# A change to a kernel

A Trainium2 kernel in raw Bass. Each change is traced through the code before it is run; then its result is given, and at the end why.

## The kernel

This version passes the check below. Parts that the changes do not touch are left out, as marked.

~~~python
from contextlib import ExitStack, contextmanager
import numpy as np
import concourse.bass as bass
from concourse import mybir
P = 128
D = 128
B, T = 8, 512
NT = B * T // P
QT = T // P
EPS = 1e-5
ALU = mybir.AluOpType
ACT = mybir.ActivationFunctionType
# ... lines 13 to 15 left out
I32 = mybir.dt.int32
class Phase:
    def __init__(self, nc, ctx, name, tail):
        self.nc, self.ctx, self.name, self.sems, self.tail = nc, ctx, name, [], tail
    def sb(self, name, shape, dt=F32):
        return self.ctx.enter_context(self.nc.sbuf_tensor(f"{self.name}_{name}", shape, dt))
    def ps(self, name, shape, dt=F32):
        return self.ctx.enter_context(self.nc.psum_tensor(f"{self.name}_{name}", shape, dt))
    def sem(self, name):
        s = self.ctx.enter_context(self.nc.semaphore(f"{self.name}_{name}"))
        self.sems.append(s)
        return s
@contextmanager
def phase(nc, name):
    with ExitStack() as ctx:
        p = Phase(nc, ctx, name, None)
        yield p
        nums = sorted(s.num for s in p.sems)
        if nums:
            with nc.Block() as block:
                @block.gpsimd
                def _(pool):
                    starts = [n for n in nums if n - 1 not in nums]
                    for a in starts:
                        pool.sem_clear(range(a, next(n for n in range(a, a + len(nums) + 1) if n not in nums)))
# ... lines 41 to 46 left out
        self.eng, self.sem, self.per, self.k = eng, sem, per, 0
# ... lines 48 to 59 left out
def norm_phase(nc, R, name, combine, ahead, second=None, store=None):
# ... lines 61 to 74 left out
        flat = lambda a, n: a[:, n * QT:(n + 1) * QT, :].rearrange("p a d -> p (a d)")
# ... lines 76 to 79 left out
            def _(sp):
                ahead(sp)
            @block.gpsimd
            def _(pool):
                nc.gpsimd.memset(half[:, :], -0.5).then_inc(s_half, 1)
                pool.wait_ge(s_half, 1)
                for n in range(B + 1):
                    if n < B:
                        pool.wait_ge(s_var, n + 1)
                        nc.gpsimd.tensor_tensor(rs[:, n], ve[:, n], half[:, :], ALU.pow).then_inc(s_rs, 1)
                    if second and n:
                        pool.wait_ge(s_var2, n)
                        nc.gpsimd.tensor_tensor(rs2[:, n - 1], ve2[:, n - 1], half[:, :], ALU.pow).then_inc(s_rs2, 1)
# ... lines 93 to 207 left out
NH, DH = 16, 8
# ... lines 209 to 222 left out
        self.s_c, self.s_ce, self.s_mk = p.sem("c"), p.sem("ce"), p.sem("mk")
        self.s_in = [p.sem(f"in{u}") for u in range(self.NB)]
# ... lines 225 to 238 left out
def project_phase(nc, R, name, M2, early, parts, vtok, arr, qscale=False, mean=None):
    w, bias, extra, s_w = early
# ... lines 241 to 245 left out
        ps = p.ps("ps", [P, 2, T])
# ... lines 247 to 252 left out
        s_put = [p.sem(f"put{k}") for k in range(4)]
# ... lines 254 to 267 left out
        NBODY = B // 2
# ... lines 269 to 374 left out
def attend_phase(nc, R, name, maps, arr, vtok, heads, lamb=None, negmax=None, aside=None):
    N = B * NH
    UN = 4
    GH = UN // maps
# ... lines 379 to 383 left out
    IT = UN * QT
# ... lines 385 to 394 left out
    PER = NP2 // QT
    with phase(nc, name) as p:
        qs, ks, gains, mb, s_in = arr.qs, arr.ks, arr.gains, arr.mb, arr.s_in
# ... lines 398 to 421 left out
        s_st = p.sem("st")
# ... lines 423 to 672 left out
def outproj_phase(nc, R, name, heads, early, mask=None):
    w, extra, s_w, loads = early
# ... lines 675 to 686 left out
        s_eps, s_c, s_sq, s_var, s_rs, s_h, s_t, s_hT, s_y, s_out = (
            p.sem(k) for k in ("eps", "c", "sq", "var", "rs", "h", "t", "hT", "y", "out"))
# ... lines 689 to 802 left out
def layer0_attention(nc, R, t, early, out):
    with ExitStack() as ctx:
        keep = lambda name, shape: ctx.enter_context(nc.sbuf_tensor(name, shape, F32))
# ... lines 806 to 813 left out
def logits_phase(nc, R, name, early, NE, lg, xT=None, func=ACT.Copy):
    xT = R.xnT if xT is None else xT
    w, b, s_w = early
# ... lines 817 to 819 left out
        pt = p.ps("pt", [P, 2, T])
        s_l, s_lT, s_t, s_lg = p.sem("l"), p.sem("lT"), p.sem("t"), p.sem("lg")
        NBODY = B // 2
# ... lines 823 to 856 left out
def top2_phase(nc, R, name, lg, NE, lower, wts, normalise, capacity=None, constants=None):
# ... lines 858 to 865 left out
        s_c, s_sub, s_exp, s_sel, s_cnt = p.sem("c"), p.sem("sub"), p.sem("exp"), p.sem("sel"), p.sem("cnt")
# ... lines 867 to 871 left out
            one = p.sb("one", [P, NT])
# ... lines 873 to 877 left out
            def _(sp):
                sp.dma_start(lo[:, :], lower).then_inc(s_c, 16)
                if capacity:
                    sp.dma_start(tri[:, 0], constants["upto"]).then_inc(s_c, 16)
                    sp.dma_start(tri[:, 1], constants["ones"]).then_inc(s_c, 16)
            @block.scalar
            def _(act):
                act.wait_ge(s_sub, 1)
                nc.scalar.activation(pr[:, :, :], pr[:, :, :], ACT.Exp).then_inc(s_exp, 1)
            if capacity:
                @block.tensor
                def _(pe):
                    pe.wait_ge(s_c, 48)
                    pe.wait_ge(s_sel, 1)
                    flat = rank[:, :, :].rearrange("p t e -> p (t e)")
                    nc.tensor.matmul(pc[:, 0, :NT * NE], tri[:, 0], flat, start=True, stop=True)
                    nc.tensor.matmul(pc[:, 1, :NT * NE], tri[:, 1], flat, start=True, stop=True).then_inc(s_cnt, 1)
# ... lines 895 to 932 left out
def turn_weights_phase(nc, R, name, wts, NE, wT, b2=None):
    with phase(nc, name) as p:
        st = p.sb("st", [P, 2, QT, NE])
        wt = p.sb("wt", [NE, 2, T])
        b = p.sb("b", [NE, D]) if b2 is not None else None
        pt = p.ps("pt", [P, 2, T])
        pf = p.ps("pf", [P, 2, T])
        s_b, s_st, s_t, s_wt, s_f, s_out = p.sem("b"), p.sem("st"), p.sem("t"), p.sem("wt"), p.sem("f"), p.sem("out")
        NBODY = B // 2
# ... lines 942 to 944 left out
                def _(sp):
                    sp.dma_start(b[:, :], b2).then_inc(s_b, 16)
# ... lines 947 to 966 left out
            def _(act):
                def body(i, first, last):
                    at = At(act, i)
                    for u in range(2):
                        act.wait_ge(s_t, at(2, u + 1))
                        if b2 is not None:
                            if not first:
                                act.wait_ge(s_f, at(2, u - 1))
                            nc.scalar.activation(wt[:, u], pt[:NE, u], ACT.Copy).then_inc(s_wt, 1)
                        else:
                            nc.scalar.activation(wT[:NE, bass.ds((i * 2 + u) * T, T)], pt[:NE, u], ACT.Copy).then_inc(s_wt, 1)
                run_bodies(act, NBODY, body)
# ... lines 979 to 1000 left out
def experts_phase(nc, R, name, NE, w1, b1, w2, wts, U=4):
    with phase(nc, name) as p:
# ... lines 1003 to 1011 left out
        s_w = [p.sem("w0"), p.sem("w1")]
        s_bs = p.sem("bs")
        s_up = p.sem("up")
        s_h = p.sem("h")
        s_o = p.sem("o")
        s_f = p.sem("f")
        NBODY = NE // 2
        IT = 2 * B
        with nc.Block() as block:
            @block.sync
            def _(sp):
                sp.dma_start(bb[:, :, :], b1).then_inc(s_b, 16)
                def body(i, first, last):
                    at = At(sp, i)
                    for v in range(2):
                        e = i * 2 + v
                        if not first:
                            sp.wait_ge(s_o, at(IT, B * (v - 1)))
                        sp.dma_start(a1[:, v].rearrange("p u f -> p (u f)"), w1[bass.ds(e, 1), :, :].rearrange("o p f -> (o p) f")).then_inc(s_w[v], 16)
                        sp.dma_start(a2[:, v].rearrange("p u f -> p (u f)"), w2[bass.ds(e, 1), :, :].rearrange("o p f -> (o p) f")).then_inc(s_w[v], 16)
                run_bodies(sp, NBODY, body)
            @block.gpsimd
            def _(pool):
                pool.wait_ge(s_b, 16)
                def body(i, first, last):
                    at = At(pool, i)
                    for v in range(2):
                        if not first:
                            pool.wait_ge(s_h, at(IT * U, B * U * (v - 1)))
                        nc.gpsimd.tensor_copy(bs[:, v], bb[:, bass.ds(i * 2 + v, 1), :].rearrange("p o u -> p (o u)")).then_inc(s_bs, 1)
                run_bodies(pool, NBODY, body)
            @block.tensor
            def _(pe):
                def body(i, first, last):
                    at = At(pe, i)
                    def up(k):
# ... lines 1048 to 1072 left out
            def _(act):
                def body(i, first, last):
                    at = At(act, i)
                    for g in range(IT):
                        v = g // B
                        if g % B == 0:
                            act.wait_ge(s_bs, at(2, v + 1))
                        for u in range(U):
                            k = g * U + u
                            act.wait_ge(s_up, at(IT * U, k + 1))
                            nc.scalar.activation(h[:, u % 2], ph[:, u % 2], ACT.Relu, bias=bs[:, v, u:u + 1]).then_inc(s_h, 1)
                run_bodies(act, NBODY, body)
            @block.vector
            def _(dve):
                def body(i, first, last):
                    at = At(dve, i)
                    for g in range(IT):
                        v, b = divmod(g, B)
                        dve.drain()
                        nc.vector.tensor_copy(ws[:, g % 2], wts[:, b * QT:(b + 1) * QT, bass.ds(i * 2 + v, 1)])
                        dve.drain()
                        dve.wait_ge(s_o, at(IT, g + 1))
# ... lines 1095 to 1098 left out
                        ins.then_inc(s_f, 1)
                run_bodies(dve, NBODY, body)
def layer0_gate(nc, R, t, early):
    with ExitStack() as ctx:
        lg = ctx.enter_context(nc.sbuf_tensor("lg0", [P, NT, 4], F32))
# ... lines 1104 to 1106 left out
        with phase(nc, "half0") as p:
            with nc.Block() as block:
                @block.vector
                def _(dve):
# ... lines 1111 to 1117 stand in the diff
        sp_ = p.sb("sp", [P, QT, N])
        sT = p.sb("sT", [P, T])
        m8 = p.sb("m8", [P, 8])
        mk = p.sb("mk", [P, T])
# ... lines 1122 to 1129 stand in the diff
                    ins = nc.vector.scalar_tensor_tensor(
                        out=sp_[:, q].rearrange("p (b h) -> p b h", h=NH),
                        in0=total[:, :, :].rearrange("p (b q) h -> p b q h", q=QT)[:, :, q],
                        scalar=-scale / T, in1=negmax[:, :].rearrange("p (b h q) -> p b h q", h=NH, q=QT)[:, :, :, q],
                        op0=ALU.mult, op1=ALU.subtract)
                ins.then_inc(s_sp, 1)
                dve.wait_ge(s_t, 1)
                nc.vector.tensor_copy(sT[:, :], pT[:, :])
                dve.drain()
                full, more = divmod(count, 8)
# ... lines 1140 to 1149 left out
                nc.vector.tensor_copy(mask[:, :, :].rearrange("p q n -> p (q n)"), pM[:, :])
            @block.tensor
            def _(pe):
                pe.wait_ge(s_sp, 1)
# ... lines 1154 to 1159 stand in the diff
                ins.then_inc(s_m, 1)
def layer1_attention(nc, R, t, early, out, sc, consts, s_in, comb, cT):
    with ExitStack() as ctx:
        keep = lambda name, shape: ctx.enter_context(nc.sbuf_tensor(name, shape, F32))
        heads = keep("heads1", [P, B * NH * QT, DH])
        vtok = keep("v1", [P, B * NH, QT, DH + 1])
        negmax = keep("negmax", [P, B * NH * QT])
        total = keep("total", [P, B * QT, NH])
        mask = keep("mask1", [P, QT, B * NH])
        parts = nc.dram_tensor("parts1", (2, B * NH, 1, 3, DH, T), BF16).ap()
        with phase(nc, "arr1") as p:
            arr = Arrivals(p, 1, parts, R.ext1, t["gain1"])
# ... lines 1172 to 1179 stand in the diff
    NE, G = 64, 8
    CH = 4
    cb, lo = consts
    with phase(nc, name) as p:
# ... lines 1184 to 1204 left out
        def step(dve, i, k):
# ... lines 1206 to 1251 left out
            elif k == 18:
                V.tensor_tensor(ms[:, :, :], sf[:, :, :], sc[:, bass.ds(i * CH, CH), :], ALU.mult)
# ... lines 1254 to 1259 left out
            elif k == 22:
                V.tensor_tensor(ms[:, :, :], ms[:, :, :], sm[:, :, :].broadcast_to([P, CH, NE]), ALU.mult)
# ... lines 1262 to 1301 stand in the diff
    SLOTS = 2 * B // PER
    HALF_P = P // 2
    with phase(nc, name) as p:
# ... lines 1305 to 1311 left out
        s_w = [p.sem("w0"), p.sem("w1")]
        s_c = [p.sem(f"c{n}") for n in range(SLOTS)]
        s_up = p.sem("up")
        s_r = p.sem("r")
        s_m = p.sem("m")
        s_h = p.sem("h")
        s_o = p.sem("o")
        s_f = p.sem("f")
        NBODY = NPAIR // 2
        IT = 2 * B
        with nc.Block() as block:
            @block.sync
            def _(sp):
                def body(i, first, last):
                    at = At(sp, i)
                    def products(v):
                        if not first:
                            sp.wait_ge(s_o, at(IT, B * (v - 1)))
# ... lines 1330 to 1345 left out
            def _(pool):
                def body(i, first, last):
                    at = At(pool, i)
                    for g in range(IT):
                        pool.wait_ge(s_r, at(IT, g + 1))
                        pool.wait_ge(s_m, at(IT, g + 1))
                        if not (first and g < RING):
                            pool.wait_ge(s_o, at(IT, g + 1 - RING))
                        nc.gpsimd.tensor_tensor(h[:, g % RING], m[:, g % RING], r[:, g % RING], ALU.mult).then_inc(s_h, 1)
                run_bodies(pool, NBODY, body)
            @block.tensor
            def _(pe):
                def body(i, first, last):
                    at = At(pe, i)
                    def up(g, first):
# ... lines 1361 to 1384 left out
            def _(act):
                def body(i, first, last):
                    at = At(act, i)
                    for g in range(IT):
                        act.wait_ge(s_up, at(IT, g + 1))
                        if not (first and g < RING):
                            act.wait_ge(s_h, at(IT, g + 1 - RING))
                        nc.scalar.activation(r[:, g % RING], ph[:, g % RING], ACT.Relu).then_inc(s_r, 1)
                run_bodies(act, NBODY, body)
            @block.vector
            def _(dve):
                def body(i, first, last):
                    at = At(dve, i)
                    def hidden(g, first):
# ... lines 1399 to 1401 left out
                        dve.wait_ge(s_up, at(IT, g + 1))
                        if not (first and g < RING):
                            dve.wait_ge(s_h, at(IT, g + 1 - RING))
# ... lines 1405 to 1408 left out
                    def add(g):
                        b = g % B
                        f = R.f[:, b * QT:(b + 1) * QT, :].rearrange("p q d -> p (q d)")
                        dve.wait_ge(s_o, at(IT, g + 1))
                        nc.vector.tensor_tensor(f, po[:, g % RING], f, ALU.add).then_inc(s_f, 1)
# ... lines 1414 to 1416 left out
                    for g in range(IT):
                        if not (last and g + AHEAD >= IT):
# ... lines 1419 to 1441 stand in the diff
                    at = At(act, i)
                    for k in range(IT):
                        act.wait_ge(s_up, at(IT, k + 1))
                        if not (first and k < 2):
                            act.wait_ge(s_h, at(IT, k - 1))
                        nc.scalar.activation(g[:, k % 2], pg[:, k % 2], ACT.Silu).then_inc(s_g, 1)
                run_bodies(act, NBODY, body)
            @block.tensor
            def _(pe):
                pe.wait_ge(s_w, 1)
                def body(i, first, last):
                    at = At(pe, i)
                    def up(k, first):
                        v, u = divmod(k, U)
                        xb = R.xnT[:, bass.ds((i * 2 + v) * T, T)]
                        if not (first and k < 2):
                            pe.wait_ge(s_h, at(IT, k - 1))
                        nc.tensor.matmul(pg[:, k % 2], w[:, 0, u], xb, start=True, stop=True)
                        nc.tensor.matmul(pu[:, k % 2], w[:, 1, u], xb, start=True, stop=True).then_inc(s_up, 1)
                    def down(k, first):
                        v, u = divmod(k, U)
                        if u == 0 and not first:
                            pe.wait_ge(s_f, at(2, v - 1))
                        pe.wait_ge(s_h, at(IT, k + 1))
# ... lines 1466 to 1475 left out
                run_bodies(pe, NBODY, body)
            @block.vector
            def _(dve):
                dve.wait_ge(s_in, 16)
                nc.vector.tensor_scalar(w[:, :, :, :].rearrange("p k u f -> p (k u f)"), wi[:, :, :, :].rearrange("p k u f -> p (k u f)"),
                                        float(np.float32(1.0 / 127.0)), None, ALU.mult).then_inc(s_w, 1)
                def body(i, first, last):
                    at = At(dve, i)
                    def hidden(k, first):
                        dve.wait_ge(s_g, at(IT, k + 1))
                        if not (first and k < 2):
                            dve.wait_ge(s_d, at(IT, k - 1))
                        nc.vector.tensor_tensor(h[:, k % 2], pu[:, k % 2], g[:, k % 2], ALU.mult).then_inc(s_h, 1)
                    if first:
                        hidden(0, True)
                    for k in range(IT):
                        if not (last and k + 1 >= IT):
                            hidden(k + 1, first)
                        v, u = divmod(k, U)
                        if u == U - 1:
                            dve.wait_ge(s_d, at(IT, k + 1))
                            dve.nop(nofuse=True)
# ... lines 1498 to 1504 stand in the diff
    STEPS = PAIRS * QT
    RING = 4
    AHEAD = 3
    BW = T + (QT - 1) * P
    BY_ACT = (2, 3)
    HALVES = (slice(0, DW), slice(DW, 2 * DW))
# ... lines 1511 to 1517 stand in the diff
        v = p.sb("v", [P, 2, QT, P])
        S = p.sb("S", [P, RING, T])
        nm = p.sb("nm", [P, 2, IR])
        E = p.sb("E", [P, IR, T])
        Z = p.sb("Z", [P, 2, IR])
# ... lines 1523 to 1534 stand in the diff
        s_pr = p.sem("pr")
        s_pc = p.sem("pc")
# ... lines 1537 to 1541 left out
        s_t = p.sem("t")
        s_wd = p.sem("wd")
        s_wa = p.sem("wa")
        s_o = p.sem("o")
# ... lines 1546 to 1551 left out
        def wait_copy(eng, at, r):
            m, rr = divmod(r, IR)
            mine = BY_ACT if rr in BY_ACT else tuple(k for k in range(IR) if k not in BY_ACT)
            eng.wait_ge(s_wa if rr in BY_ACT else s_wd, at(PAIRS * len(mine), len(mine) * m + mine.index(rr) + 1))
# ... lines 1556 to 1564 stand in the diff
                        u = m % 2
                        begin = first and m < 2
                        if not begin:
                            sp.wait_ge(s_pr, at(3 * PAIRS, 3 * m - 3))
                        sp.dma_start(w[:, u].rearrange("p k f -> p (k f)"), t["w3a"][m]).then_inc(s_w[u], 16)
                        sp.dma_start(xb[:, u], R.xnT[:, bass.ds(i * T, T)]).then_inc(s_w[u], 16)
                        if not begin:
                            sp.wait_ge(s_mx, at(ROWS, IR * (m - 1)))
# ... lines 1573 to 1594 left out
            def _(pe):
# ... lines 1596 to 1609 left out
                def scores(at, t_, first):
# ... lines 1611 to 1615 left out
                    for h in range(2):
                        rows = HALVES[h]
# ... lines 1618 to 1620 left out
                def turn(at, r, first):
# ... lines 1622 to 1804 left out
NC2 = T // C
HALF = B // 2
@contextmanager
def decay(nc, name, lg, ab, al, s_c):
    with phase(nc, name) as p:
        W4 = [P, NT, H2]
        z, az, e, s, s2, q = (p.sb(k, W4) for k in ("z", "az", "e", "s", "s2", "q"))
        s_al, s_e, s_az, s_g = (p.sem(k) for k in ("al", "e", "az", "g"))
# ... lines 1813 to 1842 left out
def conv_phase(nc, R, name, early, q, k, v, aside):
# ... lines 1844 to 1846 left out
    with phase(nc, name) as p:
# ... lines 1848 to 1853 left out
        s_fold, s_mv, s_mq, s_raw, s_qk, s_conv, s_silu, s_turn, s_v = (
# ... lines 1855 to 1857 left out
        with nc.Block() as block:
# ... lines 1859 to 1901 left out
            def _(dve):
# ... lines 1903 to 1917 left out
                def turn(c):
# ... lines 1919 to 1921 left out
                    nc.vector.transpose(vt[:, c % 2], vy[:, c % 2]).then_inc(s_turn, 1)
                scale(0)
                scale(1)
                for c in range(NV):
                    conv(c)
                    if c:
                        turn(c - 1)
                turn(NV - 1)
# ... lines 1930 to 1936 stand in the diff
                    nc.gpsimd.tensor_copy(dst[:, :, m * 32:(m + 1) * 32], vt[:, m].rearrange("p (c i) -> p c i", i=C)).then_inc(s_v, 1)
def unit_phase(nc, R, name, q, k, early, aside):
    N, PARTS = 2 * B, 2
    PER = N // PARTS
    ROWS = PER * H2
    to, back, sc = early
    with phase(nc, name) as p:
        sq = p.sb("sq", [P, 4, T])
        rt = p.sb("rt", [ROWS, PARTS, T])
        ss = p.ps("ss", [P, PARTS, T])
        pB = p.ps("pB", [P, 4, T])
        s_sq, s_ss, s_rt, s_inv, s_B, s_un = (p.sem(n) for n in ("sq", "ss", "rt", "inv", "B", "un"))
        part = lambda n: (q, k)[n % 2][:, n // 2 * T:(n // 2 + 1) * T]
# ... lines 1950 to 1957 stand in the diff
                    if n >= 4:
                        act.wait_ge(s_ss, n - 3)
                    nc.scalar.activation(sq[:, n % 4], part(n), ACT.Square).then_inc(s_sq, 1)
                def root(h):
                    act.wait_ge(s_ss, (h + 1) * PER)
                    nc.scalar.activation(rt[:, h], ss[:ROWS, h], ACT.Sqrt, bias=sc[:, 1:2], scale=sc[:, 0:1]).then_inc(s_rt, 1)
# ... lines 1964 to 1968 left out
            def _(pe):
                for n in range(N):
                    pe.wait_ge(s_sq, n + 1)
                    nc.tensor.matmul(ss[:ROWS, n // PER], to[:, n % PER], sq[:, n % 4], start=(n % PER == 0), stop=(n % PER == PER - 1)).then_inc(s_ss, 1)
                for n in range(N):
                    if n % PER == 0:
                        pe.wait_ge(s_inv, n // PER + 1)
                    if n >= 4:
                        pe.wait_ge(s_un, n - 3)
                    nc.tensor.matmul(pB[:, n % 4], back[:, n % PER], rt[:, n // PER], start=True, stop=True).then_inc(s_B, 1)
            @block.vector
            def _(dve):
                def inverse(h):
                    dve.wait_ge(s_rt, h + 1)
                    nc.vector.reciprocal(rt[:, h], rt[:, h]).then_inc(s_inv, 1)
                for h in range(PARTS):
                    inverse(h)
                for n in range(N):
                    dve.wait_ge(s_B, n + 1)
                    nc.vector.tensor_tensor(part(n), pB[:, n % 4], part(n), ALU.mult).then_inc(s_un, 1)
def chunks_phase(nc, R, name, ab, q, k, kd, inv, at_, last_g, cs, bd, own, s_c):
    LV = (2, 4, 8, 16)
    NL = len(LV)
    HP = P // 2
    FIRST, LAST = -2 * NL // 2, 2 * (B - 1) + NL
    with phase(nc, name) as p:
# ... lines 1995 to 2015 left out
        s_T, s_Lm, s_Y, s_Yc, s_Z = ([p.sem(f"{n}{v}") for v in range(2)] for n in ("T", "Lm", "Y", "Yc", "Z"))
# ... lines 2017 to 2023 left out
        def blocks(dst, lhs, rhs, n=C):
            for c in range(NC2):
                for h in range(2):
                    rows = slice(h * HP, (h + 1) * HP)
                    ins = nc.tensor.matmul(dst[rows, c * n:(c + 1) * n], lhs[rows, c].rearrange("p a i -> p (a i)"), rhs[rows, c * n:(c + 1) * n], start=True, stop=True)
            return ins
        with nc.Block() as block:
            @block.tensor
            def _(pe):
                flat = lambda a: a.rearrange("p c a i -> p (c a i)")
# ... lines 2034 to 2054 left out
                def turn(g):
# ... lines 2056 to 2199 left out
def recur_phase(nc, R, name, q, k, kd, inv, at_, last_g, v, own, s_own, gather):
    with phase(nc, name) as p:
        GW = HALF * HV
        st = p.sb("st", [P, 4, 5, HALF, 2, C])
        S = p.sb("S", [P, 2, 2, HALF, HV])
        Sg = p.sb("Sg", [P, 2, HALF, HV])
        Rr = p.sb("Rr", [P, 2, HALF, HV])
        U = p.sb("U", [P, 2, HALF, HV])
# ... lines 2208 to 2212 left out
        HP = P // 2
        s_st = p.sem("st")
# ... lines 2215 to 2217 left out
        IT = 4
        NBODY = NC2 // 2
        seqs = lambda a, g, c: a[:, g * HALF * T:(g + 1) * HALF * T].rearrange("p (b c i) -> p b c i", b=HALF, i=C)[:, :, bass.ds(c, 1), :].rearrange("p b o i -> p b (o i)")
        w4 = lambda a: a[:, :GW].rearrange("p (b d) -> p b d", d=HV)
        def vchunk(g, c):
            return v[g][:, :, :].rearrange("p (b n) (c d) -> p b (n c) d", b=HALF, d=HV)[:, :, bass.ds(c, 1), :].rearrange("p b o d -> p b (o d)")
        both = lambda a: a.rearrange("p b (o i) -> p b o i", o=1).broadcast_to([P, HALF, 2, C])
        mine = own[:, :].rearrange("p (o a i) -> p o a i", o=1, i=1).broadcast_to([P, HALF, 2, C])
        with nc.Block() as block:
            @block.gpsimd
            def _(pool):
                pool.wait_ge(s_own, 48)
                def body(i, first, last):
                    at = At(pool, i)
                    for n in range(IT):
                        cc, g = divmod(n, 2)
                        if not first:
                            pool.wait_ge(s_O, at(IT, n - 3))
# ... lines 2236 to 2243 stand in the diff
            def _(pe):
                wide = lambda a: a.rearrange("p a i -> p (a i)")
# ... lines 2246 to 2252 left out
                def body(i, first, last):
# ... lines 2254 to 2256 left out
                    for cc in range(2):
                        begin = first and cc == 0
                        for g in range(2):
                            n = cc * 2 + g
                            pe.wait_ge(s_st, at(IT, n + 1))
                            if not begin:
                                pe.wait_ge(s_S, at(IT, n - 1))
                            small(w4(pA[:, g]), st[:, n, 0], S[:, g, cc]).then_inc(s_A, 1)
                        for g in range(2):
# ... lines 2266 to 2268 left out
                            small(w4(pU[:, g]), st[:, n, 3], Rr[:, g]).then_inc(s_U, 1)
# ... lines 2270 to 2351 left out
def output2_phase(nc, R, name, o, wg, nw, wo, xn, y_all, xr, moe, rows, old, gather, begun, s_get):
    SPAN = NC2 * HV // D
    PARTS = HALF
# ... lines 2355 to 2361 left out
        on = p.sb("on", [P, 2, T])
# ... lines 2363 to 2366 left out
        py = p.ps("py", [P, 2, T])
        s_w, s_eps, s_g, s_sg, s_sq, s_ss, s_rt, s_on, s_gt, s_y, s_o, s_a, s_x = (
            p.sem(n) for n in ("w", "eps", "g", "sg", "sq", "ss", "rt", "on", "gt", "y", "o", "a", "x"))
# ... lines 2370 to 2375 left out
            def _(sp):
                for dst, part in ((wgs[:, :, :], wg), (wos[:, :, :], wo), (nws[:, :], nw)):
                    sp.dma_start(dst, part).then_inc(s_w, 16)
                for j in range(B):
                    sp.dma_start(seq(xr, j), xn[:, place(j) * QT:(place(j) + 1) * QT, :].rearrange("p n d -> p (n d)")).then_inc(s_xr[j // 2], 16)
                for n in range(PARTS):
                    sp.wait_ge(s_on, 2 * n + 1)
                    sp.dma_start(R.x[:, n * SPAN:(n + 1) * SPAN, :], old[:, n * SPAN:(n + 1) * SPAN, :]).then_inc(s_x, 16)
                sp.wait_ge(s_x, 16 * PARTS)
            @block.gpsimd
            def _(pool):
                for m in range(begun, 2 * NT):
                    gather(m)
# ... lines 2389 to 2500 left out
        one = p.sb("one", [P, NT])
# ... lines 2502 to 2504 left out
        pt = p.ps("pt", [P, 2, T])
        aw, ab, s_aw = early
        s_l, s_lT, s_t, s_la = p.sem("l"), p.sem("lT"), p.sem("t"), p.sem("la")
        s_c, s_sub, s_exp, s_sel, s_cnt = p.sem("c"), p.sem("sub"), p.sem("exp"), p.sem("sel"), p.sem("cnt")
# ... lines 2509 to 2511 left out
        flat = lambda a: a.rearrange("p t e f -> p t (e f)")
        with nc.Block() as block:
            @block.sync
            def _(sp):
                for dst, src in ((lo[:, :], t["lower8"]), (tri[:, 0], t["upto"]), (tri[:, 1], t["ones"]),
                                 (base[:, 0], t["base2"]), (dump[:, :, 0], t["dump2"])):
                    sp.dma_start(dst, src).then_inc(s_c, 16)
                parking(sp)
# ... lines 2520 to 2610 left out
def packed_experts_phase(nc, R, name, NE, CAP, w1, b1, w2, b2, xin, yout, s_in, n_in, behind, decaying):
    U, Q, RING = 4, CAP // P, 3
    HW = CAP // 2
    with phase(nc, name) as p:
# ... lines 2615 to 2622 left out
        pt = p.ps("pt", [P, 2 * T])
        ph = p.ps("ph", [P, 2, 2, T])
        po = p.ps("po", [P, 2 * T])
        s_w = [p.sem(f"w{v}") for v in range(RING)]
        s_t, s_xT, s_up, s_h, s_o, s_y = (p.sem(k) for k in ("t", "xT", "up", "h", "o", "y"))
        s_st = [p.sem("st0"), p.sem("st1")]
        rows = lambda a, e: a[e * CAP:(e + 1) * CAP, :].rearrange("(q p) d -> p q d", p=P)
        with nc.Block() as block:
# ... lines 2631 to 2656 left out
            def _(pe):
                def turn(e):
# ... lines 2659 to 2709 left out
            def _(dve):
                decaying[1](dve)
                for e in range(NE):
                    dve.wait_ge(s_w[e % RING], 80 * (e // RING + 1))
                    dve.wait_ge(s_o, e + 1)
                    if e >= 2:
                        dve.wait_ge(s_st[e % 2], 16 * (e // 2))
                    nc.vector.tensor_tensor(y[:, e % 2], po[:, :CAP].rearrange("p (q d) -> p q d", d=D),
                                            br[:, e % RING].rearrange("p (o d) -> p o d", o=1).broadcast_to([P, Q, D]), ALU.add).then_inc(s_y, 1)
NE2, CAP2 = 8, 640
def layer2_attention(nc, R, t, moe, gate, early, al, s_al):
    with ExitStack() as ctx:
        keep = lambda name, shape: ctx.enter_context(nc.sbuf_tensor(name, shape, F32))
        park = {n: nc.dram_tensor(f"park_{n}", (P, NT, D), F32).ap() for n in "xs"}
# ... lines 2724 to 2735 left out
        with phase(nc, "park") as p:
            s_out, s_w, s_f, s_to = p.sem("out"), p.sem("w"), p.sem("f"), p.sem("to")
            def parking(sp):
                sp.dma_start(ws, t["w2a"]).then_inc(s_w, 16)
                sp.dma_start(ts, t["taps"]).then_inc(s_w, 16)
                sp.dma_start(fold, t["folds2"]).then_inc(s_f, 16)
# ... lines 2742 to 2744 left out
                for n in "xs":
                    sp.dma_start(park[n], {"x": R.x, "s": R.s}[n][:, :, :]).then_inc(s_out, 16)
            logits_phase(nc, R, "lg_2", gate, NE2, l2)
            choose_phase(nc, R, "choose2", l2, NE2, t, CAP2, moe.wj, moe.put, moe.get, parking, early, 2 * H2, lg)
            with nc.Block() as block:
                @block.sync
                def _(sp):
                    sp.wait_ge(s_out, 32)
                    sp.wait_ge(s_w, 32)
                    sp.wait_ge(s_f, 16)
                    sp.wait_ge(s_to, 48)
        flat = lambda a: a[:, :, :].rearrange("p n d -> p (n d)")
# ... lines 2757 to 2768 stand in the diff
            cs = p.sb("cs", [P, 8, C])
            own = p.sb("own", [P, 2])
# ... lines 2771 to 2776 left out
            with decay(nc, "decay", lg, ab, al, s_al) as decaying:
                packed_experts_phase(nc, R, "exp2", NE2, CAP2, t["w1_2"], t["b1_2"], t["w2_2"], t["b2r_2"], moe.xin, moe.yout, moe.s_put, 16 * 2 * NT, tiles, decaying)
            chunks_phase(nc, R, "chunks", ab, q, k, kd, inv, at_, last_g, cs, bd, own, s_c)
            with phase(nc, "rows") as p2:
                rows = [p2.sb(f"r{j}", [P, NT, D]) for j in range(2)]
                s_get = [p2.sem(f"get{n}") for n in range(HALF)]
                def gather(m):
# ... lines 2784 to 2790 stand in the diff
    with phase(nc, "pre0") as p:
        w, bias, qsc = p.sb("w", [P, 5, P]), p.sb("bias", [P, 5]), p.sb("qsc", [P, 1])
        gw, gb = p.sb("gw", [P, 4]), p.sb("gb", [4, 1])
        wo, ln = p.sb("wo", [P, D]), p.sb("ln", [P, 2])
        s_w, s_g, s_o = p.sem("w"), p.sem("g"), p.sem("o")
        def ahead(sp):
            for m, k in enumerate(("wq0", "wk0", "wq1", "wk1", "wv")):
                sp.dma_start(w[:, m], t[k]).then_inc(s_w, 16)
            sp.dma_start(bias[:, :4], t["zero4"]).then_inc(s_w, 16)
            sp.dma_start(bias[:, 4:], t["zero1"]).then_inc(s_w, 16)
            sp.dma_start(qsc[:, :], t["qscale0"]).then_inc(s_w, 16)
            sp.dma_start(gw[:, :], t["gw0"]).then_inc(s_g, 16)
            sp.dma_start(gb[:, :], t["gb0"]).then_inc(s_g, 16)
            sp.dma_start(wo[:, :], t["wo"]).then_inc(s_o, 16)
            sp.dma_start(ln[:, :], t["ln0"]).then_inc(s_o, 16)
        norm_phase(nc, R, "norm0", before, ahead)
        layer0_attention(nc, R, t, (w, bias, qsc, s_w), (wo[:, :], ln, s_o, 32))
        layer0_gate(nc, R, t, (gw, gb, s_g))
def layer1(nc, R, t, before):
    with phase(nc, "pre1") as p:
# ... lines 2811 to 2813 left out
        scores, comb = p.sb("scores", [P, NT, 64]), p.sb("comb", [P, NT, 64])
        cT = nc.dram_tensor("weights1", (68, B * T), F32).ap()
        wo, bo = p.sb("wo", [P, D]), p.sb("bo", [P, QT, D])
        s_w, s_g, s_in, s_o = p.sem("w"), p.sem("g"), p.sem("in"), p.sem("o")
        def ahead(sp):
# ... lines 2819 to 2828 left out
            sp.dma_start(lo[:, :], t["lower8"]).then_inc(s_in, 16)
            ZR = 10
            for k in range(NE2 * CAP2 // (ZR * P)):
                sp.dma_start(R.moe.xin[k * ZR * P:(k + 1) * ZR * P, :].rearrange("(p q) d -> p (q d)", p=P), t["zeros"]).then_inc(R.moe.s_zero, 16)
            sp.dma_start(R.moe.yout[NE2 * CAP2:, :], t["zeros"][0:1, :D]).then_inc(R.moe.s_zero, 16)
        norm_phase(nc, R, "norm1", before, ahead)
        logits_phase(nc, R, "lg_1", (gw, gb, s_g), 64, scores, func=ACT.Sigmoid)
        layer1_attention(nc, R, t, (w, bias, hmask, s_w), (wo[:, :], bo[:, :, :], s_o, 32), scores, (cb[:, :], lo[:, :]), s_in, comb, cT)
        pairs_phase(nc, R, "pairs", 34, t["up1"], t["down1"], cT)
def layer2(nc, R, t, before):
    with ExitStack() as ctx:
        R.xn2T = ctx.enter_context(nc.sbuf_tensor("xn2T", [P, B * T], F32))
        moe = R.moe
        moe.wj = ctx.enter_context(nc.sbuf_tensor("moe_w", [P, NT, 2], F32))
        moe.put = ctx.enter_context(nc.sbuf_tensor("moe_put", [P, NT, 2], I32))
        moe.get = ctx.enter_context(nc.sbuf_tensor("moe_get", [P, NT, 2], I32))
        with phase(nc, "pre2") as p:
# ... lines 2846 to 2848 left out
            s_g, s_a, s_al = p.sem("g"), p.sem("a"), p.sem("al")
            def ahead(sp):
                sp.dma_start(gw[:, :], t["gw2"]).then_inc(s_g, 16)
                sp.dma_start(gb[:, :], t["gb2"]).then_inc(s_g, 16)
                sp.dma_start(aw[:, :], t["wba"]).then_inc(s_a, 16)
                sp.dma_start(ab_[:, :], t["bba"]).then_inc(s_a, 16)
                sp.dma_start(al[:, :], t["alog"]).then_inc(s_al, 16)
# ... lines 2856 to 2864 stand in the diff
    rows = lambda a, *shape: f(np.broadcast_to(a, (P, *shape)))
    t = {"x": f(inp["L0_attn_inputs"]), "ident": np.eye(P, dtype=np.float32)}
    for k in ("wq0", "wk0", "wq1", "wk1", "wv", "wo"):
# ... lines 2868 to 2876 left out
    pos, one = np.arange(T), np.ones(T)
    hi, lo8 = pos // 256 * 256, pos % 256
    t["ext0"] = f(np.stack([[one, one, -hi, -lo8] + [0 * one] * 3, [hi, lo8, one, one] + [one] * 3]).transpose(1, 0, 2).astype(np.float32))
# ... lines 2880 to 2885 left out
        e, _, ff = w1.shape
# ... lines 2887 to 2901 left out
    up = inp["L1_ffn_up_w"].reshape(32, 2, P, 64).transpose(0, 2, 1, 3).reshape(32, P, P)
# ... lines 2903 to 2916 left out
    t["bo3"] = rows(np.tile(inp["L3_attn_bo"], QT)[None], QT * D)
# ... lines 2918 to 2929 left out
    one = np.eye(32, dtype=np.float32).reshape(8, H2, 32)
# ... lines 2931 to 2935 left out
    t["nw2"] = f(np.tile(inp["L2_attn_norm_w"].reshape(2, 1, 32), (1, H2, 1)).reshape(2, P).T)
# ... lines 2937 to 2947 left out
def program(nc, t, out, layers=(0, 1, 2, 3), dbg=None):
    with ExitStack() as ctx:
        R = Resident()
        def keep(name, shape, dt=F32):
            return ctx.enter_context(nc.sbuf_tensor(name, shape, dt))
        R.x = keep("x", [P, NT, D])
        R.xnT = keep("xnT", [P, B * T])
        R.s = keep("s", [P, NT, D])
        R.f = keep("f", [P, NT, D])
        R.ident = keep("ident", [P, P])
        R.lam, R.ln2 = keep("lam", [P, 1]), keep("ln2", [P, 2])
        R.ext0 = nc.dram_tensor("ext0_b", (7, 2, T), BF16).ap()
        R.ext1 = nc.dram_tensor("ext1_b", (3, 2, T), BF16).ap()
        R.masks = nc.dram_tensor("masks_b", (P, 3, P), BF16).ap()
        R.moe = Packed()
        R.moe.xin = nc.dram_tensor("moe_in", (NE2 * CAP2 + 2 * B * T, D), F32).ap()
        R.moe.yout = nc.dram_tensor("moe_out", (NE2 * CAP2 + 1, D), F32).ap()
        with phase(nc, "moe2") as p:
            R.moe.s_zero, R.moe.s_put = p.sem("zero"), p.sem("put")
            load_phase(nc, R, t)
            for n, layer in enumerate(layers):
                before = n > 0
                LAYERS[layer](nc, R, t, before)
            final_phase(nc, R, out)
def load_phase(nc, R, t):
    with phase(nc, "load") as p:
# ... lines 2974 to 2979 left out
        s_in, s_l, s_dot, s_e, s_c, s_cb, s_out = (p.sem(k) for k in ("in", "l", "dot", "e", "c", "cb", "out"))
# ... lines 2981 to 3014 left out
            def _(act):
                act.wait_ge(s_dot, 1)
                nc.scalar.activation(e[:, :], dot[:, :], ACT.Exp).then_inc(s_e, 1)
# ... lines 3018 to 3020 left out
        s_exp, s_dve, s_y, s_out = p.sem("exp"), p.sem("dve"), p.sem("y"), p.sem("out")
# ... lines 3022 to 3024 left out
            def _(act):
                for n in range(B):
                    if n >= 2:
                        act.wait_ge(s_dve, 2 * (n - 1))
                    nc.scalar.activation(ex[:, n % 2], R.f[:, n * QT:(n + 1) * QT, :].rearrange("p a d -> p (a d)"),
                                         ACT.Silu).then_inc(s_exp, 1)
            @block.vector
            def _(dve):
                c = Chain(dve, s_dve, 2)
                for n in range(B):
                    c.step(n)
                    e = ex[:, n % 2]
                    s, x = (a[:, n * QT:(n + 1) * QT, :].rearrange("p a d -> p (a d)") for a in (R.s, R.x))
                    dve.wait_ge(s_exp, n + 1)
                    c.link(nc.vector.tensor_tensor(e, e, s, ALU.mult))
                    c.did(nc.vector.tensor_tensor(x, e, x, ALU.add))
            @block.sync
            def _(sp):
                for n in range(B):
                    sp.wait_ge(s_dve, 2 * (n + 1))
                    sp.dma_start(od[:, n * QT:(n + 1) * QT, :], R.x[:, n * QT:(n + 1) * QT, :]).then_inc(s_out, 16)
                sp.wait_ge(s_out, 16 * B)
# ... lines 3047 to 3061 left out
~~~

## The check

Each version is built for the chip and then run in the instruction-level simulator with its race detector on. The run must end, and the outputs must be finite and agree with the reference within bounds. A version can fail by a data race, a semaphore race, a deadlock, NaN or inf, wrong values, a read of memory that it has not written, or a refusal by the build. The simulator fills memory that was never written with NaN and refuses most reads of bytes that still belong to an earlier tile.

## Change 1, to the kernel above

~~~diff
--- before.py
+++ after.py
@@ -1111,7 +1111,7 @@
                     nc.vector.memset(wts[:, :, 4:6], 0.5)
         turn_weights_phase(nc, R, "turn0", wts, 6, None, b2=t["b2_0"])
         experts_phase(nc, R, "ex0", 6, t["w1_0"], t["b1_0"], t["w2_0"], wts)
-def pick_phase(nc, R, name, negmax, total, count, mask):
+def pick_phase(nc, R, name, negmax, total, count, mask, comb, NE, cT, s_out):
     with phase(nc, name) as p:
         N = B * NH
         GONE = -3.0e38
@@ -1122,8 +1122,29 @@
         pT = p.ps("pT", [P, T])
         pM = p.ps("pM", [P, T])
         s_sp, s_t, s_mk, s_m = p.sem("sp"), p.sem("t"), p.sem("mk"), p.sem("m")
+        wt = p.sb("wt", [cT.shape[0], B * T])
+        pW = p.ps("pW", [P, 2, T])
+        s_one, s_turn, s_wt = p.sem("one"), p.sem("turn"), p.sem("wt")
         scale = DH ** -0.5
         with nc.Block() as block:
+            @block.gpsimd
+            def _(pool):
+                nc.gpsimd.memset(wt[NE:, :], 1.0).then_inc(s_one, 1)
+                pool.drain()
+                nc.gpsimd.memset(R.f[:, :, :], 0.0)
+            @block.sync
+            def _(sp):
+                for n in range(B):
+                    sp.wait_ge(s_wt, n + 1)
+                    sp.dma_start(cT[:NE, n * T:(n + 1) * T], wt[:NE, n * T:(n + 1) * T]).then_inc(s_out, 16)
+                sp.wait_ge(s_one, 1)
+                sp.dma_start(cT[NE:, :], wt[NE:, :]).then_inc(s_out, 16)
+                sp.wait_ge(s_out, 16 * (B + 1))
+            @block.scalar
+            def _(act):
+                for n in range(B):
+                    act.wait_ge(s_turn, n + 1)
+                    nc.scalar.activation(wt[:NE, n * T:(n + 1) * T], pW[:NE, n % 2], ACT.Copy).then_inc(s_wt, 1)
             @block.vector
             def _(dve):
                 for q in range(QT):
@@ -1154,6 +1175,12 @@
                 for q in range(QT):
                     ins = nc.tensor.transpose(pT[:, q * P:(q + 1) * P], sp_[:, q], R.ident[:, :])
                 ins.then_inc(s_t, 1)
+                for n in range(B):
+                    if n >= 2:
+                        pe.wait_ge(s_wt, n - 1)
+                    for q in range(QT):
+                        ins = nc.tensor.transpose(pW[:NE, n % 2, q * P:(q + 1) * P], comb[:, n * QT + q], R.ident[:, :])
+                    ins.then_inc(s_turn, 1)
                 pe.wait_ge(s_mk, 1)
                 for q in range(QT):
                     ins = nc.tensor.transpose(pM[:, q * P:(q + 1) * P], mk[:, q * P:(q + 1) * P], R.ident[:, :])
@@ -1172,8 +1199,8 @@
             project_phase(nc, R, "proj1", 2, early, parts, vtok, arr, mean={"sum": total})
             with routing(nc, "route", sc, consts, s_in, comb) as step:
                 attend_phase(nc, R, "att1", 1, arr, vtok, heads, negmax=negmax, aside=step)
-        spread_phase(nc, R, "spread", comb, 64, cT)
-        pick_phase(nc, R, "pick", negmax, total, int(0.6 * 256), mask)
+        with phase(nc, "spread") as p:
+            pick_phase(nc, R, "pick", negmax, total, int(0.6 * 256), mask, comb, 64, cT, p.sem("out"))
         outproj_phase(nc, R, "out1", heads, out, mask=mask)
 @contextmanager
 def routing(nc, name, sc, consts, s_in, comb):
@@ -1262,40 +1289,6 @@
             elif k == 23:
                 V.tensor_scalar(comb[:, bass.ds(i * CH, CH), :], ms[:, :, :], 2.5, None, ALU.mult)
         yield step
-def spread_phase(nc, R, name, comb, NE, cT):
-    ROWS = cT.shape[0]
-    with phase(nc, name) as p:
-        st = p.sb("st", [P, 2, QT, NE])
-        wt = p.sb("wt", [ROWS, B * T])
-        pt = p.ps("pt", [P, 2, T])
-        s_one, s_st, s_t, s_wt, s_out = p.sem("one"), p.sem("st"), p.sem("t"), p.sem("wt"), p.sem("out")
-        NBODY = B // 2
-        with nc.Block() as block:
-            @block.sync
-            def _(sp):
-                sp.wait_ge(s_one, 1)
-                sp.dma_start(cT[NE:, :], wt[NE:, :]).then_inc(s_out, 16)
-                for n in range(B):
-                    sp.wait_ge(s_wt, n + 1)
-                    sp.dma_start(cT[:NE, n * T:(n + 1) * T], wt[:NE, n * T:(n + 1) * T]).then_inc(s_out, 16)
-                sp.wait_ge(s_out, 16 * (B + 1))
-            @block.vector
-            def _(dve):
-                nc.vector.memset(wt[NE:, :], 1.0).then_inc(s_one, 1)
-                nc.vector.memset(R.f[:, :, :], 0.0)
-            @block.tensor
-            def _(pe):
-                for n in range(B):
-                    if n >= 2:
-                        pe.wait_ge(s_wt, n - 1)
-                    for q in range(QT):
-                        ins = nc.tensor.transpose(pt[:NE, n % 2, q * P:(q + 1) * P], comb[:, n * QT + q], R.ident[:, :])
-                    ins.then_inc(s_t, 1)
-            @block.scalar
-            def _(act):
-                for n in range(B):
-                    act.wait_ge(s_t, n + 1)
-                    nc.scalar.activation(wt[:NE, n * T:(n + 1) * T], pt[:NE, n % 2], ACT.Copy).then_inc(s_wt, 1)
 def pairs_phase(nc, R, name, NPAIR, w1, w2, cT):
     RING, AHEAD = 4, 3
     PER = 2
@@ -1419,23 +1412,19 @@
                             hidden(g + AHEAD, first)
                         add(g)
                 run_bodies(dve, NBODY, body)
-def layer3_gate(nc, R, t):
+def layer3_gate(nc, R, wi, s_in):
     U = 3
     with phase(nc, "glu") as p:
-        wi = p.sb("wi", [P, 3, U, P], I32)
         w = p.sb("w", [P, 3, U, P])
         g = p.sb("g", [P, 2, T])
         h = p.sb("h", [P, 2, T])
         pg = p.ps("pg", [P, 2, T])
         pu = p.ps("pu", [P, 2, T])
         po = p.ps("po", [P, 2, T])
-        s_in, s_w, s_up, s_g, s_h, s_d, s_o, s_f = (p.sem(k) for k in ("in", "w", "up", "g", "h", "d", "o", "f"))
+        s_w, s_up, s_g, s_h, s_d, s_o, s_f = (p.sem(k) for k in ("w", "up", "g", "h", "d", "o", "f"))
         NBODY = B // 2
         IT = 2 * U
         with nc.Block() as block:
-            @block.sync
-            def _(sp):
-                sp.dma_start(wi[:, :, :, :].rearrange("p k u f -> p (k u f)"), t["w3"]).then_inc(s_in, 16)
             @block.scalar
             def _(act):
                 def body(i, first, last):
@@ -1498,7 +1487,7 @@
                             nc.vector.tensor_copy(R.f[:, bass.ds((i * 2 + v) * QT, QT), :].rearrange("p q d -> p (q d)"),
                                                   po[:, v]).then_inc(s_f, 1)
                 run_bodies(dve, NBODY, body)
-def layer3_attention(nc, R, t):
+def layer3_attention(nc, R, t, bo, wo, s_c):
     PAIRS, DW = 8, 64
     IR = 2 * QT
     ROWS = PAIRS * IR
@@ -1511,7 +1500,6 @@
     with phase(nc, "att3") as p:
         bias = p.sb("bias", [P, 2, 2 * BW])
         w = p.sb("w", [P, 2, 3, P])
-        wo = p.sb("wo", [P, PAIRS, P])
         xb = p.sb("xb", [P, 2, T])
         qT = p.sb("qT", [P, 2, T])
         kT = p.sb("kT", [P, 2, T])
@@ -1523,12 +1511,10 @@
         rz = p.sb("rz", [P, 2, IR])
         WT = p.sb("WT", [P, RING, T])
         oT = p.sb("oT", [P, T])
-        bo = p.sb("bo", [P, QT * D])
         pA = p.ps("pA", [P, T])
         pS = p.ps("pS", [P, 2, 2, T])
         pT = p.ps("pT", [P, 2, T])
         pO = p.ps("pO", [P, T])
-        s_c = p.sem("c")
         s_z = p.sem("z")
         s_w = [p.sem("w0"), p.sem("w1")]
         s_b = [p.sem("b0"), p.sem("b1")]
@@ -1556,9 +1542,6 @@
         with nc.Block() as block:
             @block.sync
             def _(sp):
-                sp.dma_start(bo[:, :], t["bo3"]).then_inc(s_c, 16)
-                for a in range(PAIRS):
-                    sp.dma_start(wo[:, a], t["wo3"][a]).then_inc(s_c, 16)
                 def body(i, first, last):
                     at = At(sp, i)
                     for m in range(PAIRS):
@@ -1930,7 +1913,8 @@
             @block.gpsimd
             def _(pool):
                 for c in range(NV):
-                    aside(pool, c)
+                    for m in range(3 * c, 3 * c + 3):
+                        aside(pool, m)
                     pool.wait_ge(s_turn, c + 1)
                     i, u, m = c // 4, c // 2 % 2, c % 2
                     dst = v[u][:, i * (NC2 * HV // D):(i + 1) * (NC2 * HV // D), :].rearrange("p n (c d) -> p (n c) d", d=HV)
@@ -1950,8 +1934,8 @@
         with nc.Block() as block:
             @block.gpsimd
             def _(pool):
-                for n in range(N, 2 * N):
-                    aside(pool, n)
+                for m in range(3 * N, 4 * N):
+                    aside(pool, m)
             @block.scalar
             def _(act):
                 def square(n):
@@ -2236,8 +2220,7 @@
                         for m, src in enumerate((k, q, kd)):
                             ins = nc.gpsimd.tensor_tensor(st[:, n, m], both(seqs(src, g, i * 2 + cc)), mine, ALU.mult)
                         ins.then_inc(s_st, 1)
-                        if n < 3:
-                            gather(i * 3 + n)
+                        gather(i * IT + n)
                 for i in range(NBODY):
                     body(i, i == 0, i == NBODY - 1)
             @block.tensor
@@ -2757,12 +2740,11 @@
         q = R.xnT[:, :]
         v = (R.x, R.f)
         k, kd = kb[:, :], flat(R.s)
-        def scatter(pool, slot):
-            if slot == 0:
+        def scatter(pool, m):
+            if m == 0:
                 pool.wait_ge(moe.s_zero, 80)
-            for m in range(slot * 2, slot * 2 + 2):
-                n, j = divmod(m, 2)
-                nc.gpsimd.indirect_dma_start(moe.xin, bass.IndirectOffsetOnAxis(ap=moe.put[:, n, j:j + 1], axis=0), R.s[:, n], None).then_inc(moe.s_put, 16)
+            n, j = divmod(m, 2)
+            nc.gpsimd.indirect_dma_start(moe.xin, bass.IndirectOffsetOnAxis(ap=moe.put[:, n, j:j + 1], axis=0), R.s[:, n], None).then_inc(moe.s_put, 16)
         conv_phase(nc, R, "conv", (ws, ts, fold), q, k, v, scatter)
         unit_phase(nc, R, "unit", q, k, (to, back, sc), scatter)
         with phase(nc, "tiles") as p:
@@ -2784,7 +2766,7 @@
                     n, j = divmod(m, 2)
                     nc.gpsimd.indirect_dma_start(rows[j][:, n], None, moe.yout, bass.IndirectOffsetOnAxis(ap=moe.get[:, n, j:j + 1], axis=0)).then_inc(s_get[n * HALF // NT], 16)
                 recur_phase(nc, R, "recur", q, k, kd, inv, at_, last_g, v, own, s_c, gather)
-                output2_phase(nc, R, "out2", v, t["wg2"], t["nw2"], t["wo2"], park["s"], flat(R.s), k, moe, rows, park["x"], gather, 3 * NC2 // 2, s_get)
+                output2_phase(nc, R, "out2", v, t["wg2"], t["nw2"], t["wo2"], park["s"], flat(R.s), k, moe, rows, park["x"], gather, 2 * NC2, s_get)
 class Packed:
     pass
 def layer0(nc, R, t, before):
@@ -2856,9 +2838,18 @@
             norm_phase(nc, R, "norm2", before, ahead, second=(R.ln2[:, 0:1], R.ln2[:, 1:2]), store=R.s)
             layer2_attention(nc, R, t, moe, (gw, gb, s_g), (aw, ab_, s_a), al, s_al)
 def layer3(nc, R, t, before):
-    norm_phase(nc, R, "norm3", before, lambda sp: None)
-    layer3_attention(nc, R, t)
-    layer3_gate(nc, R, t)
+    with phase(nc, "pre3") as p:
+        bo, wo = p.sb("bo", [P, QT * D]), p.sb("wo", [P, 8, P])
+        wi = p.sb("wi", [P, 3, 3, P], I32)
+        s_c, s_in = p.sem("c"), p.sem("in")
+        def ahead(sp):
+            sp.dma_start(bo[:, :], t["bo3"]).then_inc(s_c, 16)
+            for a in range(8):
+                sp.dma_start(wo[:, a], t["wo3"][a]).then_inc(s_c, 16)
+            sp.dma_start(wi[:, :, :, :].rearrange("p k u f -> p (k u f)"), t["w3"]).then_inc(s_in, 16)
+        norm_phase(nc, R, "norm3", before, ahead)
+        layer3_attention(nc, R, t, bo, wo, s_c)
+        layer3_gate(nc, R, wi, s_in)
 LAYERS = {0: layer0, 1: layer1, 2: layer2, 3: layer3}
 def layout(inp):
     f = lambda a: np.ascontiguousarray(a)
~~~

### Trace

1. The diff, in order:
 - `pick_phase` takes `comb, NE, cT, s_out`. It gains SBUF `wt`, PSUM `pW`, sems `one`, `turn`, `wt`, blocks for gpsimd, sync and scalar, and 32 more transposes on tensor.
 - `layer1_attention` drops `spread_phase` and wraps pick in a phase "spread" that owns `out`. The body of `spread_phase` is deleted.
 - `layer3_gate` receives `wi` and `s_in`; `layer3_attention` receives `bo, wo, s_c`. Their allocations and loads go.
 - `conv_phase` calls `aside` for three m per c; `unit_phase` calls it for 3N..4N-1.
 - `recur_phase` gathers once per n with index `i * IT + n`.
 - `scatter` now takes one m. `begun` becomes `2 * NC2`.
 - `layer3` opens a phase "pre3" with `bo`, `wo`, `wi`, `s_c`, `s_in` and loads them through `ahead`.

2. PSUM in pick: `pT` and `pM` are 512 fp32 each, one bank each; `pW` is two banks. That is 4 of 8. Each plane `pW[:, n % 2]` is 2 KiB, one bank, so ScalarE reading plane 0 and TensorE writing plane 1 touch different banks.

3. Can plane reuse race? TensorE for n=0 and n=1 has no wait; the planes are new. At n=2, `pe.wait_ge(s_wt, n - 1)` asks 1, which is ScalarE's copy of n=0 done. At n=5 it asks 4, the copy of n=3, same plane 1. At n=7 it asks 6, the copy of n=5. ScalarE waits `s_turn` >= n+1, placed on the fourth transpose of a group; the Trainium skill says matmuls complete in program order, so the first three are covered. Reuse is ordered.

4. Can the merged tensor queue deadlock? Its order is `s_sp` (VectorE, no dependence on new work), pT transposes with `s_t`, eight pW groups needing only ScalarE, `s_mk` from VectorE, then pM. ScalarE needs only `s_turn`. VectorE needs `s_t` before and `s_m` after. The new group lies between `s_t` and `s_mk`, and nothing in it waits for VectorE. No cycle.

5. Does VectorE reading `pT` meet a tensor write? pW and pM are other banks, and pT is written only before `s_t`. The input `comb[:, n * QT + q]` is [128, 64], n*QT+q runs 0..31, and the output is 64 partitions by 128 columns. `comb` was finished in the routing phase, and pick only reads it. Operands match.

6. `wt` is [68, 4096]. GpSimd memsets rows 64..67, an SBUF target and legal; ScalarE writes rows 0..63. These are disjoint. SP waits `s_wt` n+1 and stores columns n*512..n*512+511, then waits `s_one` 1 and stores rows 64..67. No column is written again, so a store in flight meets no writer. All rows of `cT` are stored: 64 rows in eight pieces and four in one.

7. `s_out` gets 9 DMAs, 144 in all. The only wait is `16 * (B + 1)` = 144, the full sum, so no intermediate value can be filled by a different DMA. The outer phase clears it after pick's block, when SP has passed 144. The inner seven sems are cleared by pick's own exit. `s_wt` is waited by both tensor and SP; all increments come from ScalarE in order.

8. Is `R.f` memset on GpSimd free of partners? VectorE's printed lines in pick touch `sp_`, `total`, `negmax`, `sT`, `pT`, `pM`, `mask`, not `R.f`; the tensor, scalar and sync blocks do not use `R.f` either. Lines 1140 to 1149 are left out, but the function had no `R.f` role in the old order, where `R.f` was zero before pick and needed by `pairs_phase` later. The memset has no increment, as the removed VectorE one had none; outproj and its blocks stand between it and the first `add`. The `pool.drain()` only orders it after the first memset. SBUF: wt adds 16 KiB to about 6 KiB in pick, beside four resident 16 KiB tensors, 40 KiB of keeps and 16 KiB of scores and comb. That is far from 208 KiB.

9. Removed waits: `spread_phase`'s own waits go with its buffers. Does anything after it depend on its end? Outproj starts after the pick block, where SP holds until cT has landed. `cT` is read only in `pairs_phase`. Closed.

10. Scatter coverage: c//4 indexes four spans of NC2*HV/D = 8 chunks out of NT=32, with old slots 0..15 in conv and 16..31 in unit, hence NV=16. New conv: c=0 gives 0,1,2; c=7 gives 21,22,23; c=15 gives 45,46,47. Unit with N=16 gives 48..63. The union is 0..63, each once, so `s_put` totals 64*16 = 1024 = `16 * 2 * NT`. The `s_zero` wait of 80 comes at m=0; the zero loads are 5120/1280=4 plus 1, five DMAs, 80. All later scatters follow it on the same sequencer.

11. Do the conv and unit writers touch a scatter source? The source is `R.s[:, n]`; conv writes q=`R.xnT`, k=`kb`, v=`R.x, R.f`; unit writes q and k. `kd` over `R.s` is used later, after the experts that take `s_put` 1024. Issuing earlier makes no new overlap.

12. Gather coverage: C=32 (four levels 2..16, and 64-row blocks of 2 by C), so NC2=16 and NBODY=8. Index i*4+n: i=0 gives 0..3, i=4 gives 16..19, i=7 gives 28..31. Output2 starts at `2 * NC2` = 32 and goes to 63. The old pair was 24 and `3 * NC2 // 2` = 24, the same fit. Each `s_get` still receives 8 chunks times 2 gathers. Destinations `rows` have no other user in recur, and yout was complete for the earlier gathers too. Closed.

13. Layer 3 loads: `s_c` gets bo plus 8 wo, 9*16 = 144, the same count and order as the removed lines; the wait lines in att3 are left out, yet the count they must meet is unchanged. `s_in` gets 16, and VectorE's `dve.wait_ge(s_in, 16)` precedes reading `wi`. Shape [P,3,3,P] equals [P,3,U,P] with U=3, I32 retained. `pre3` stays open until the gate returns, so the bytes live and the sems are not cleared between.

14. Space: wo 4096, bo 2048, wi 4608 bytes. Att3 sums to about 67 KiB beside 64 KiB resident and this 10.5 KiB. Fits. Could the early DMA overwrite live layer 2 data? Output2's SP waits `s_x`, and its blocks end before `pre3` opens. The printed lines leave nothing reading there.

15. Weighing: no fault stands. The riskiest new access is ScalarE's `wt[:NE]` copy and the pW reuse, closed by `pe.wait_ge(s_wt, n - 1)`; next is the earlier load of wo and wi, closed by sems held in `pre3`. The forecast is a pass, with residual doubt in unprinted att3 and norm lines.

Verdict before the run: it passes the check (chance of passing: 86 in 100).

### Result

The version passed the check. It also gave the right result on a Trainium2 chip.

## Why change 1 passed

A near version failed with a data race:

~~~text
RaceCondition: Serialization hazard (Pool instruction with Q7 core 0 writing SBUF partitions 64-79 then Pool instruction with Q7 core 4 writing SBUF partitions 64-79): the earlier instruction is Pool instruction #704 and engine Pool is only synchronized with Pool instructions through #703 when the current instruction issues; two Q7 cores both reading, or both writing, the same 16 SBUF partitions at the same time can corrupt data and hang the Pool engine (seen on trn2 hardware). Make the Pool engine wait for the earlier instruction's completion before it issues the current one.
Earlier instruction:
[cut]
~~~

From that version to this one:

~~~diff
--- before.py
+++ after.py
@@ -1131,4 +1131,5 @@
             def _(pool):
                 nc.gpsimd.memset(wt[NE:, :], 1.0).then_inc(s_one, 1)
+                pool.drain()
                 nc.gpsimd.memset(R.f[:, :, :], 0.0)
             @block.sync
~~~

The easiest place to break is the new Pool block, where two memsets follow each other. `wt[NE:, :]` starts at partition 64, and Q7 cores are counted from the operand's start, so core 0 serves partitions 64-79. `R.f[:, :, :]` starts at partition 0, so core 4 serves 64-79. The bytes lie in different tensors, yet two cores write in the same 16 partitions.

Program order does not separate them. The Trainium skill's GPSIMD Engine Reference says a core starts its share of the next Pool instruction while others may still be in the previous one. The near version lacked `pool.drain()`, and its message names this pair: Pool instruction #704 with core 0, then a Pool instruction with core 4, with Pool synchronized only through #703. `.then_inc(s_one, 1)` did not help there, since only SP waits on `s_one`.

Here `pool.drain()` stands between the memsets, and the skill's PSUM page says a drain waits for the engine to go fully idle. The deciding rule, that two cores must not both write one 16-partition group at a time, comes from the message. The removed code ran both memsets on VectorE, so no Q7 core took part.

The trace in hindsight. The outcome was reached without the main risk. Step 8 notes that `pool.drain()` orders the second memset after the first, but never asks why that order matters: no start partition or Q7 core is worked out. Step 15 then names the `wt[:NE]` copy and `pW` reuse as the riskiest access, closed by `pe.wait_ge(s_wt, n - 1)`; those are sound, but the near version's failure lay elsewhere. The recounts hold: 144 on `s_out`, 64 scatters making 1024, gathers 0 to 31 then 32 to 63, and 10,752 bytes in `pre3`. Steps 10 and 12 infer `NV` and `C` from surrounding shapes, and step 13 leans on unprinted att3 waits. The pass settles those doubts for the tested build.

To carry over. When memsets move from VectorE to Pool and consecutive ones start at different partitions, map each Q7 core from the operand's start partition and check that a drain or completion wait separates them, even when the tensors are disjoint.
